# A change to a kernel

A Trainium2 kernel in raw Bass. Each change is traced through the code before it is run; then its result is given, and at the end why.

## The inputs

From the reference program:

~~~python
kernel_name = 'mk_adaln_attn_ffn_d1_seqx_r4_6fad38'
~~~

The reference program's inputs, by name, type and shape:

~~~text
x: float32 [64, 64, 512]
itok_B_0_7: int32 [64]
fside_8xS_0: float32 [8, 64]
itok_B_0_6: int32 [64]
L0_cond_weights: float32 [8, 64, 64]
L0_attn_WA: float32 [512, 256]
L0_attn_bA: float32 [256]
L0_attn_WB: float32 [256, 64]
L0_attn_bB: float32 [64]
L0_attn_WC: float32 [256, 1024]
L0_attn_bC: float32 [1024]
L0_attn_WUQ: float32 [128, 2048]
L0_attn_WUK: float32 [128, 2048]
L0_attn_WUV: float32 [128, 2048]
L0_attn_WZ: float32 [2048, 512]
L0_attn_bZ: float32 [512]
L0_cond2_W: float32 [512, 512]
L0_cond2_A: float32 [8, 16, 512]
L0_cond2_Bm: float32 [8, 512, 16]
L0_cond2_scalings: float32 [8]
L0_ffn_Wg: float32 [512, 4]
L0_ffn_bg: float32 [4]
L0_ffn_W1: float32 [4, 512, 2048]
L0_ffn_W2: float32 [4, 2048, 512]
~~~

## The kernel

This version passes the check below. Parts that the changes do not touch are left out, as marked.

~~~python
from contextlib import ExitStack
import numpy as np
import concourse.bass as bass
from concourse import mybir
F32 = mybir.dt.float32
F32R = mybir.dt.float32r
BF16 = mybir.dt.bfloat16
I32 = mybir.dt.int32
U32 = mybir.dt.uint32
ALU = mybir.AluOpType
ACT = mybir.ActivationFunctionType
AX = mybir.AxisListType.X
# ... lines 13 to 18 stand in the diff
TC = T // P
GB = 8
NG = B // GB
GT = GB * C
NPAIR = GT // P
NU = NH // 2
NTOK = B * C
NT = NTOK // P
NE, HID = 4, 2048
CAP = NTOK // NE
NCH = CAP // P
HC = HID // P
BITS = 3
TRIALS = 30 // BITS
# ... lines 33 to 39 stand in the diff
def const_columns():
    def rope(feature, size):
        theta = np.exp(-(feature // 2).astype(np.float32) / np.float32(size)
                       * np.log(np.float32(10000.0))).astype(np.float32)
        angle = (np.arange(1, C + 1, dtype=np.float32)[None] * theta[:, None]).astype(np.float32)
        sign = np.where(feature % 2 == 0, -1.0, 1.0).astype(np.float32)[:, None]
        return np.cos(angle), np.sin(angle) * sign
    p = np.arange(P)
    pairs = [rope(u * P + p, DR * NH) for u in range(NU)]
# ... lines 49 to 55 stand in the diff
        "before": p[:, None] < p[None], "iota": np.broadcast_to(p[None], (P, P)), "adapter": p[:, None] // RANK,
        "tile": np.broadcast_to(np.arange(NT)[None], (P, NT)),
        "fold": p[:, None] % NE == np.arange(NE)[None],
        "trial": np.broadcast_to(trial.view(np.float32), (P, CANDS * TRIALS)),
    }
def const_table(name):
    columns = const_columns()
    return np.concatenate([columns[n] for n in TABLES[name]], 1).astype(np.float32)
# ... lines 64 to 70 left out
def spread_weights(nc, K, dve, g, batches):
    for j in batches:
        h, n = j % 2, j // 2
        rows = slice(h * C, (h + 1) * C)
        s = dve.value_load(K["subj"][0:1, bass.ds(g * GB + j, 1)], min_val=0, max_val=NSUB - 1)
        nc.vector.tensor_copy(K["wblk"][rows, n, rows], K["wsub"][rows, bass.ds(s, 1), :].squeeze(1)
                              ).then_inc(K.sems["wblk_ready"], 1)
def absorb_weights(nc, K, A, W):
    HG = NH // 4
    with ExitStack() as ctx:
        def sb(name, shape, dt=F32):
            return ctx.enter_context(nc.sbuf_tensor(name, shape, dt))
        def bank(name):
            return ctx.enter_context(nc.psum_tensor(name, [P, 512], F32))
        def sem(name):
            return ctx.enter_context(nc.semaphore(name))
        up = {n: sb(f"up_{n}", [P, NH * DH]) for n in "qkv"}
        wz_own = sb("wz_raw", [P, 2, NPAIR, T])
        wz = (K["stage"], K["x_res"], wz_own[:, 0, :, :], wz_own[:, 1, :, :])
# ... lines 90 to 95 stand in the diff
        bank_m = [bank(f"w_m{i}") for i in range(4)]
        consts_in = sem("consts_in")
        up_in = {n: sem(f"up{n}_in") for n in "qkv"}
        up_more = [sem(f"up_in{i}") for i in range(1, HG)]
        wz_in = [sem(f"wz_in{i}") for i in range(HG)]
        small_in, wa_in, wc_in = sem("small_in"), sem("wa_in"), sem("wc_in")
# ... lines 102 to 105 left out
        s_hi, s_lo = sem("w_s_hi"), sem("w_s_lo")
        sum_mm = sem("w_sum_mm")
        zeroed = sem("w_zeroed")
        block = ctx.enter_context(nc.Block())
        wz_d = A["WZ"].rearrange("(h d) n -> d h n", d=DH)
        @block.sync
        def _(sp):
            sp.dma_start(K["always"][:, :], A["always"]).then_inc(consts_in, 16)
# ... lines 114 to 124 left out
                if i == 1:
                    sp.dma_start(wc[:, :, :], A["WC"].rearrange("(c p) n -> p c n", p=P)).then_inc(wc_in, 16)
            x_first = A["x"].rearrange("(g n j) c t -> g (j c) n t", n=NPAIR, j=2)[0]
            sp.wait_ge(m_mm, 4)
            sp.dma_start(K["stage"][:, :, :], x_first).then_inc(K.sems["x_in"], 16)
# ... lines 130 to 152 stand in the diff
                    if i >= 2:
                        act.wait_ge(a_mm if n == "q" else m_mm, i - 1 if n == "q" else 4 * (i - 1))
                    nc.scalar.copy(upT[n][:, i % 2, :], bank_t[n][:, :]).then_inc(t_ev[n], 1)
            transposed(0)
            for i in range(HG):
                if i + 1 < HG:
                    transposed(i + 1)
                act.wait_ge(a_mm, i + 1)
                nc.scalar.copy(W["Ah"][:, 512 * i:512 * i + 512], bank_a[:, :]).then_inc(a_hi, 1)
                for j in range(4):
                    act.wait_ge(m_mm, 4 * i + j + 1)
                    nc.scalar.copy(W["Mh"][:, 4 * i + j, :], bank_m[j][:, :]).then_inc(m_hi, 1)
                if i == 1:
                    act.wait_ge(wa_in, 16)
                    nc.scalar.copy(W["WAh"][:, :, :], wa[:, :, :]).then_inc(s_hi, 1)
                    act.wait_ge(wc_in, 16)
                    nc.scalar.copy(W["WCh"][:, :, :], wc[:, :, :]).then_inc(s_hi, 1)
# ... lines 170 to 177 stand in the diff
                                    ALU.subtract).then_inc(s_lo, 1)
            pool.wait_ge(s_hi, 2)
            nc.gpsimd.tensor_tensor(W["WCl"][:, :, :], wc[:, :, :], W["WCh"][:, :, :].bitcast(F32),
                                    ALU.subtract).then_inc(s_lo, 1)
            pool.wait_ge(s_hi, 3)
# ... lines 183 to 188 stand in the diff
                dve.wait_ge(t_mm["k"], i + 1)
                if i >= 2:
                    dve.wait_ge(a_mm, i - 1)
                nc.vector.tensor_copy(upT["k"][:, i % 2, :], bank_t["k"][:, :]).then_inc(t_ev["k"], 1)
            transposed(0)
            for i in range(HG):
# ... lines 195 to 197 left out
                nc.vector.tensor_tensor(W["Al"][:, 512 * i:512 * i + 512], bank_a[:, :],
                                        W["Ah"][:, 512 * i:512 * i + 512].bitcast(F32),
                                        ALU.subtract).then_inc(a_lo, 1)
                for j in range(4):
                    h = 4 * i + j
                    dve.wait_ge(m_hi, h + 1)
                    nc.vector.tensor_tensor(W["Ml"][:, h, :], bank_m[j][:, :], W["Mh"][:, h, :].bitcast(F32),
# ... lines 205 to 213 stand in the diff
        @block.tensor
        def _(pe):
            def transposes(i):
                for n in "qkv":
                    if i >= 1:
# ... lines 219 to 222 left out
                    for j in range(4):
                        h = 4 * i + j
                        last = nc.tensor.transpose(bank_t[n][:, j * P:(j + 1) * P], up[n][:, h * P:(h + 1) * P],
                                                   K.parts["ident"])
                    last.then_inc(t_mm[n], 1)
            pe.wait_ge(consts_in, 16)
            transposes(0)
            for i in range(HG):
# ... lines 231 to 244 left out
                for j in range(4):
                    if i >= 1:
                        pe.wait_ge(m_lo, 4 * (i - 1) + j + 1)
                    nc.tensor.matmul(bank_m[j][:, :], upT["v"][:, s, j * P:(j + 1) * P], wz[i][:, j, :],
                                     start=True, stop=True).then_inc(m_mm, 1)
            pe.wait_ge(wa_in, 16)
            pe.wait_ge(t_ev["k"], HG)
            for i in range(2):
                for c in range(TC):
                    last = nc.tensor.matmul(bank_t["k"][:, 2 * i:2 * i + 2], wa[:, c, i * L:(i + 1) * L],
                                            K.parts["ones"][:, 0:2], start=c == 0, stop=c == TC - 1)
            last.then_inc(sum_mm, 1)
def lora_tiles(K):
    return (K["wblk"][:, :, :].rearrange("p n d -> p (n d)"),
            K["wsub"][:, :, :].rearrange("p n d -> p (n d)").rearrange("p (c n r) -> p c n r", c=TC, n=NADAPT))
HB = NH // 2
UB = NU // 2
STEPS = 2 * NPAIR
def attention(nc, K, A, W, out):
    with ExitStack() as ctx:
        def sb(name, shape, dt=F32):
            return ctx.enter_context(nc.sbuf_tensor(name, shape, dt))
        def bank(name):
            return ctx.enter_context(nc.psum_tensor(name, [P, 512], F32))
        def sem(name):
            return ctx.enter_context(nc.semaphore(name))
# ... lines 271 to 273 left out
        region = nc.sbuf_base
        kabs = sb("k_absorbed", [P, HB, GT])
        half_region = TC * GT * 4
        cond_h = nc.alloc_sbuf_tensor_at("cond_h", [P, TC, GT], F32R, offset=region)
        cond_l = nc.alloc_sbuf_tensor_at("cond_l", [P, TC, GT], F32R, offset=region + half_region)
        q32 = sb("q32", [P, GT])
        lat_h, lat_l = sb("lat_h", [P, 2, GT], F32R), sb("lat_l", [P, 2, GT], F32R)
        kv_tok = sb("kv_tok", [P, GB, L])
# ... lines 282 to 288 stand in the diff
        probT = sb("probT", [P, UB, P])
        mix_h = sb("mix_h", [P, 2, 2, UB, P], F32R)
        mix_l = sb("mix_l", [P, 2, 2, UB, P], F32R)
        kv32 = sb("kv32", [P, GT + C])
        assert nc.sbuf_base <= SMALL_AT
        lat32 = (kv32[:, 0:GT], q32[:, :])
        bank_p = [bank("bank_p0"), bank("bank_p1")]
        bank_s = ctx.enter_context(nc.psum_tensor("bank_s", [P, 2, 512], F32))
# ... lines 297 to 302 left out
        S.update((n, K.sems[n]) for n in ("x_in", "wblk_ready"))
        xres_in = K.xres_in
        x2_out = K.x2_out
        block = ctx.enter_context(nc.Block())
        x_d = A["x"].rearrange("(g n j) c t -> g (j c) n t", n=NPAIR, j=2)
        out_d = out.rearrange("(g n j) c t -> g (j c) n t", n=NPAIR, j=2)
        NR = NU + 1
# ... lines 310 to 343 left out
                    sp.wait_ge(x2_out[1], g * 32 + 32)
                    sp.dma_start(x_res[:, NPAIR - 1, :], x_d[g + 1, :, NPAIR - 1, :]).then_inc(xres_in[NPAIR - 1], 16)
            over_groups(sp, first, body)
        @block.gpsimd
        def _(pool):
# ... lines 349 to 356 stand in the diff
                nc.gpsimd.tensor_tensor(k_rope[:, :].rearrange("p (b t) -> p b t", b=GB),
                                        raw[:, 0, :].rearrange("p (b t) -> p b t", b=GB),
                                        K.parts["cosk"].unsqueeze(1).to_broadcast([P, GB, C]),
                                        ALU.mult).then_inc(S["cos_ev"], 1)
            def q_cos(g, u):
                pool.wait_ge(S["raw_ev"], g * NR + u + 2)
                cos = K.parts["cosq"][:, u * C:(u + 1) * C]
                nc.gpsimd.tensor_tensor(q_rope[:, u % UB, :].rearrange("p (b t) -> p b t", b=GB),
                                        raw[:, (u + 1) % 2, :].rearrange("p (b t) -> p b t", b=GB),
                                        cos.unsqueeze(1).to_broadcast([P, GB, C]), ALU.mult).then_inc(S["cos_ev"], 1)
            def gated(g, i):
                pool.wait_ge(S["inv_ev"], g * STEPS + i + 1)
                nc.gpsimd.tensor_tensor(prob[:, i % 2, :, :], prob[:, i % 2, :, :],
                                        rinv[:, :].unsqueeze(2).to_broadcast([P, HB, C]),
# ... lines 371 to 384 left out
            def body(g, more):
                gated(g, 2)
                residual_bias(g, 0)
                for u in range(UB, NU):
# ... lines 389 to 405 left out
        def _(act):
            def latent_bias(g):
                act.wait_ge(S["bias_mm"], g + 1)
                for i in range(2):
                    nc.scalar.activation(lat_bias[i][:, :], bank_p[0][:, :], ACT.Identity, bias=K["bA"][:, i:i + 1],
                                         scale=K["colsum"][:, i:i + 1]).then_inc(S["lb_ev"], 1)
            def cond_hi(g, c):
                act.wait_ge(S["cond_mm"], g * TC + c + 1)
                nc.scalar.copy(cond_h[:, c, :], bank_p[(c + 1) % 2][:, :]).then_inc(S["cond_hi"], 1)
            def latent_hi(g, i):
                act.wait_ge(S["lat_ev"], g * 2 + i + 1)
                nc.scalar.copy(lat_h[:, i, :], lat32[i]).then_inc(S["lat_hi"], 1)
            def kv_tokens(g, k):
                act.wait_ge(S["kvt_mm"], g * 2 + k + 1)
                nc.scalar.copy(kv_tok[:, 4 * k:4 * k + 4, :], bank_p[k][:, :].rearrange("p (n l) -> p n l", n=4)
                               ).then_inc(S["kvt_ev"], 1)
            def keys_raw(g):
                act.wait_ge(S["lat_ev"], g * 2 + 2)
                act.wait_ge(S["keys_mm"], g + 1)
                nc.scalar.activation(raw[:, 0, :], bank_p[1][:, :], ACT.Identity, bias=K["bB"][:, 0:1]
                                     ).then_inc(S["raw_ev"], 1)
            def q_raw(g, u):
                act.wait_ge(S["qr_mm"], g * NU + u + 1)
# ... lines 429 to 431 left out
                nc.scalar.activation(raw[:, (u + 1) % 2, :], bank_p[q_bank(u)][:, :], ACT.Identity, bias=K["bC"][:, u:u + 1]
                                     ).then_inc(S["raw_ev"], 1)
            def keys_absorbed(g, h):
                act.wait_ge(S["ka_mm"], g * NH + h + 1)
                nc.scalar.copy(kabs[:, h % HB, :], bank_p[key_bank(h)][:, :]).then_inc(S["ka_ev"], 1)
# ... lines 437 to 440 left out
            def prob_transposed(g, i):
                act.wait_ge(S["pt_mm"], g * STEPS + i + 1)
                nc.scalar.copy(probT[:, :, :], bank_t[:, :].rearrange("p (u q) -> p u q", u=UB)
                               ).then_inc(S["pt_ev"], 1)
            def mix_hi(g, i):
                for h in range(2):
                    act.wait_ge(S[("mix0_mm", "mix1_mm")[h]], g * STEPS + i + 1)
                    nc.scalar.copy(mix_h[:, i % 2, h, :, :], bank_m[h][:, :].rearrange("p (u q) -> p u q", u=UB)
# ... lines 449 to 465 left out
            def body(g, more):
# ... lines 467 to 473 left out
                for u in range(UB + 1, NU):
# ... lines 475 to 520 left out
        def _(dve):
            def cond_lo(g, c):
                dve.wait_ge(S["cond_hi"], g * TC + c + 1)
                nc.vector.tensor_tensor(cond_l[:, c, :], bank_p[(c + 1) % 2][:, :], cond_h[:, c, :].bitcast(F32),
                                        ALU.subtract).then_inc(S["cond_lo"], 1)
            def latent(g, i):
                dve.wait_ge(S["lb_ev"], g * 2 + 2)
                dve.wait_ge(S["lat_mm"], g * 2 + i + 1)
                nc.vector.tensor_tensor(lat32[i], bank_p[1 - i][:, :], lat_bias[i][:, :],
                                        ALU.add).then_inc(S["lat_ev"], 1)
            def wrap_keys(g):
                nc.vector.tensor_tensor(kv32[:, GT:GT + C], bank_p[1][:, 0:C], lat_bias[0][:, 0:C],
                                        ALU.add).then_inc(S["wrap_ev"], 1)
            def latent_lo(g, i):
                dve.wait_ge(S["lat_hi"], g * 2 + i + 1)
                nc.vector.tensor_tensor(lat_l[:, i, :], lat32[i], lat_h[:, i, :].bitcast(F32),
                                        ALU.subtract).then_inc(S["lat_lo"], 1)
            def turn(r, k, sin):
# ... lines 539 to 541 left out
                nc.vector.stream_shuffle(swapped[:, :], raw[:, k, :], [i ^ 1 for i in range(32)]
                                         ).then_inc(S["swap_ev"], 1)
                dve.wait_ge(S["swap_ev"], r + 1)
                v = swapped[:, :].rearrange("p (b t) -> p b t", b=GB)
                nc.vector.tensor_tensor(v, v, sin.unsqueeze(1).to_broadcast([P, GB, C]), ALU.mult
                                        ).then_inc(S["sin_ev"], 1)
                dve.wait_ge(S["sin_ev"], r + 1)
            def keys_rope(g):
                r = g * NR
                dve.wait_ge(S["lat_ev"], g * 2 + 2)
                turn(r, 0, K.parts["sink"])
                dve.wait_ge(S["cos_ev"], r + 1)
                nc.vector.tensor_tensor(k_rope[:, :], k_rope[:, :], swapped[:, :], ALU.add
                                        ).then_inc(S["rope_done"], 1)
            def queries_rope(g, u):
                r = g * NR + 1 + u
                turn(r, (u + 1) % 2, K.parts["sinq"][:, u * C:(u + 1) * C])
                dve.wait_ge(S["cos_ev"], r + 1)
                nc.vector.tensor_tensor(q_rope[:, u % UB, :], q_rope[:, u % UB, :], swapped[:, :], ALU.add
                                        ).then_inc(S["rope_done"], 1)
            def mix_lo(g, i):
                for h in range(2):
                    dve.wait_ge(S[("mix0_hi", "mix1_hi")[h]], g * STEPS + i + 1)
                    nc.vector.tensor_tensor(mix_l[:, i % 2, h, :, :], bank_m[h][:, :].rearrange("p (u q) -> p u q", u=UB),
                                            mix_h[:, i % 2, h, :, :].bitcast(F32), ALU.subtract
                                            ).then_inc(S[("mix0_lo", "mix1_lo")[h]], 1)
            def per_head(row):
                return row[:, :].unsqueeze(2).to_broadcast([P, HB, C])
            def less_max(g, i, first=False):
# ... lines 571 to 574 left out
                nc.vector.scalar_tensor_tensor(out=score[:, :, :].rearrange("p (h u) t -> p h (u t)", h=2),
                                               in0=bank_s[:, :, 0:UB * C], scalar=SCALE,
                                               in1=K.parts["mask"].unsqueeze(1).to_broadcast([P, 2, UB * C]),
# ... lines 578 to 581 left out
                nc.vector.tensor_tensor(score[:, :, :], score[:, :, :], per_head(rmax),
                                        ALU.subtract).then_inc(S["sub_ev"], 1)
# ... lines 584 to 673 left out
                x2_tile(g, 7)
            over_groups(dve, first, body)
        @block.tensor
        def _(pe):
            def bias_rows(g, first=False):
# ... lines 679 to 685 stand in the diff
                    pe.wait_ge(S["x_in"], g * 16 + 16)
                    pe.wait_ge(S["wblk_ready"], g * GB + GB)
                    if not first:
                        pe.wait_ge(S["ka_ev"], g * NH)
                elif c == 1:
# ... lines 691 to 693 left out
                for n in range(NPAIR):
                    last = nc.tensor.matmul(bank_p[(c + 1) % 2][:, n * P:(n + 1) * P], x_cond[:, n, c * P:(c + 1) * P],
                                            K["wblk"][:, n, :], start=True, stop=True)
                last.then_inc(S["cond_mm"], 1)
            def latent(g, i):
                if i == 0:
                    pe.wait_ge(S["cond_lo"], g * TC + TC)
                split_product(nc, bank_p[1 - i][:, :], [((W["WAh"][:, c, i * L:(i + 1) * L],
# ... lines 702 to 704 left out
            def kv_tokens(g):
                pe.wait_ge(S["wrap_ev"], g + 1)
                for k in range(2):
                    pe.wait_ge(S["ka_ev"], g * NH + HB - 1 + k)
                    for n in range(4):
                        b = 4 * k + n
                        last = nc.tensor.transpose(bank_p[k][:, n * P:(n + 1) * P], kv32[:, b * C:b * C + P],
                                                   K.parts["ident"])
                    last.then_inc(S["kvt_mm"], 1)
            def rope_keys(g):
                pe.wait_ge(S["lat_lo"], g * 2 + 2)
                pe.wait_ge(S["wrap_ev"], g + 1)
                split_product(nc, bank_p[1][:, :], [((W["WBh"][:, i, :, :].rearrange("p j d -> p (j d)"),
# ... lines 718 to 720 left out
            def q_rope_mm(g, u):
# ... lines 722 to 728 left out
                split_product(nc, bank_p[q_bank(u)][:, :], [((W["WCh"][:, i, cols], W["WCl"][:, i, cols]),
                                                         (lat_h[:, i, :], lat_l[:, i, :])) for i in range(2)]
                              ).then_inc(S["qr_mm"], 1)
            def keys_absorbed(g, h):
# ... lines 733 to 743 left out
                split_product(nc, bank_p[key_bank(h)][:, :], [((W["Ah"][:, cols], W["Al"][:, cols]),
                                                         (lat_h[:, 0, :], lat_l[:, 0, :]))]
                              ).then_inc(S["ka_mm"], 1)
            def scores(g, i, first=False):
# ... lines 748 to 753 left out
                half = [slice(j * C, (j + 1) * C) for j in range(2)]
                tok = [slice((2 * n + j) * C, (2 * n + j + 1) * C) for j in range(2)]
                for h in range(2):
                    for j in range(2):
                        nc.tensor.matmul(bank_s[half[j], h, 0:UB * C].rearrange("p (u t) -> p u t", u=UB), q32[:, tok[j]],
                                         kabs[:, :, tok[j]].rearrange("p (u h) t -> p h u t", h=2)[:, h, :, :],
                                         start=True, stop=False)
                for u in range(UB):
                    for h in range(2):
                        rows = slice(h * DR, (h + 1) * DR)
                        for j in range(2):
                            last = nc.tensor.matmul(bank_s[half[j], h, u * C:(u + 1) * C], q_rope[rows, u, tok[j]],
                                                    k_rope[rows, tok[j]], start=False, stop=u == UB - 1)
                last.then_inc(S["s_mm"], 1)
            def prob_transpose(g, i):
                pe.wait_ge(S["prob_ev"], g * STEPS + i + 1)
                pe.wait_ge(S["pt_ev"], g * STEPS + i)
                for u in range(UB):
                    last = nc.tensor.transpose(bank_t[:, u * P:(u + 1) * P],
                                               prob[:, i % 2, 2 * u:2 * u + 2, :].rearrange("p h k -> p (h k)"),
                                               K.parts["ident"])
                last.then_inc(S["pt_mm"], 1)
            def mix(g, i):
# ... lines 777 to 783 left out
                for j in range(2):
                    for h in range(2):
                        rows = slice(h * C, (h + 1) * C)
                        toks = slice(j * C, (j + 1) * C)
                        last[h] = nc.tensor.matmul(bank_m[h][:, :].rearrange("p (u q) -> p u q", u=UB)[:, :, toks],
                                                   kv_tok[rows, (2 * n + j - h) % GB, :], probT[rows, :, toks],
# ... lines 790 to 906 left out
CH = BT // P
# ... lines 908 to 921 left out
def routing(nc, K, A, x2, flat, R):
    with ExitStack() as ctx:
        def sb(name, shape, dt=F32):
            return ctx.enter_context(nc.sbuf_tensor(name, shape, dt))
        def bank(name):
            return ctx.enter_context(nc.psum_tensor(name, [P, 512], F32))
        def sem(name):
            return ctx.enter_context(nc.semaphore(name))
        NR = NADAPT * RANK
        EJ = NE * NT
        c = K.parts
        NV = 5
        w_raw = K["stage"]
        ROW = NT * NV * NCH // 2
# ... lines 936 to 941 left out
        logitT = sb("logitT", [2 * NE, GT])
        x_in_sb = (K["x_res"], K["rows"])
        HALF = TC * GT * 4
        half_at = {("h", 1): K["xh_at"] + HALF, ("l", 1): K["xl_at"] + HALF, ("h", 2): nc.sbuf_base}
        late_h = sb("xTh", [P, SLOTS - 2, TC, GT], F32R)
        half_at["h", 3] = half_at["h", 2] + HALF
        half_at["l", 2] = nc.sbuf_base
        late_l = sb("xTl", [P, SLOTS - 2, TC, GT], F32R)
        xTh = [K["xh"][:, k, :, :] for k in range(2)] + [late_h[:, k, :, :] for k in range(SLOTS - 2)]
        xTl = [K["xl"][:, k, :, :] for k in range(2)] + [late_l[:, k, :, :] for k in range(SLOTS - 2)]
        low32 = sb("low32", [NR, GT])
        lowh, lowl = sb("lowh", [NR, SLOTS, GT], F32R), sb("lowl", [NR, SLOTS, GT], F32R)
# ... lines 954 to 957 left out
        adapt, scal = sb("adapt", [P, B], I32), sb("scal", [P, 1])
        lora_sel = sb("lora_sel", [P, B])
# ... lines 960 to 967 left out
        ei = sb("ei", [P, NT, NE], I32)
        esum, einv = sb("esum", [P, NT]), sb("einv", [P, NT])
        gate, key = sb("gate", [P, NE, NT]), sb("key", [P, NE, NT])
        thr = sb("thr", [P, NE], I32)
        cand = sb("cand", [P, NE, CANDS], I32)
# ... lines 973 to 976 left out
        step_bits = sb("step_bits", [P, NE], I32)
# ... lines 978 to 985 left out
        pos = sb("pos", [P, NE, NT], I32)
        pos_lo, slot_lo, slot_hi = sb("pos_lo", [P, NE, NT], I32), sb("slot_lo", [P, NE, NT]), sb("slot_hi", [P, NE, NT])
# ... lines 988 to 992 left out
        lo_halves = [nc.alloc_sbuf_tensor_at(f"is_lo{slot}{half}", [P, 2, LQ, P], BF16, offset=half_at[half, slot])
                     for slot in (1, 2) for half in ("h", "l")]
        lo_free = (EARLY + 3) * NPAIR
        row = [nc.alloc_sbuf_tensor_at(f"row{e}", [P, NT, NV, NCH], BF16, offset=half_at["h", 3] + e * 4 * ROW)
# ... lines 997 to 1013 left out
        def _(sp):
            sp.dma_start(x_in_sb[1][:, :, :], x_d[group_of(1)]).then_inc(x_in[1], 16)
            with nc.allow_non_contiguous_dma(reason="small operands, once"):
                sp.dma_start(bg[:, :], A["bg"].partition_broadcast(P)).then_inc(S["a_in"], 16)
                sp.dma_start(adapt[:, :], A["adapt"].partition_broadcast(P)).then_inc(S["a_in"], 16)
                for n in range(NADAPT):
                    sp.dma_start(scal[n * RANK:(n + 1) * RANK, :],
                                 A["scalings"][n:n + 1].partition_broadcast(RANK)).then_inc(S["a_in"], 16)
# ... lines 1022 to 1047 left out
        def _(act):
            def copy(out, bk, ready, count, done):
                act.wait_ge(S[ready], count)
                nc.scalar.copy(out, bk).then_inc(S[done], 1)
# ... lines 1052 to 1056 left out
            def front(g):
# ... lines 1058 to 1063 left out
                nc.scalar.copy(lowh[:, s, :], low32[:, :]).then_inc(S["low_hi"], 1)
            def back_tile(n):
# ... lines 1066 to 1068 left out
                nc.scalar.copy(flat_sb[:, n % 4, :], bank_f[n % 2][:, :]).then_inc(S["fl_ev"], 1)
# ... lines 1070 to 1088 left out
        def _(dve):
# ... lines 1090 to 1095 left out
            def low_part(out, bk, hi, ready, count, done):
                dve.wait_ge(S[ready], count)
                v.tensor_tensor(out, bk, hi.bitcast(F32), ALU.subtract).then_inc(S[done], 1)
# ... lines 1099 to 1101 left out
            def front(g):
# ... lines 1103 to 1116 left out
                v.tensor_tensor(lowl[:, s, :], low32[:, :], lowh[:, s, :].bitcast(F32),
                                ALU.subtract).then_inc(S["low_lo"], 1)
            def logits_out(g):
                dve.wait_ge(S["lg_mm"], g + 1)
                v.tensor_tensor(logit[:, group_of(g) * NPAIR:(group_of(g) + 1) * NPAIR, :],
                                bank_l[:, 0:NPAIR * NE].rearrange("p (t e) -> p t e", e=NE),
                                bg[:, :].unsqueeze(1).to_broadcast([P, NPAIR, NE]), ALU.add).then_inc(S["lg_ev"], 1)
# ... lines 1124 to 1171 left out
                lambda: v.tensor_copy(ones_b[:, :], c["ones"]),
                lambda: v.tensor_copy(before_b[:, :], c["before"]),
# ... lines 1174 to 1180 left out
                lambda: v.tensor_copy(val[:, :, :, 1], c["part"].unsqueeze(2).to_broadcast([P, NE, NT])),
# ... lines 1182 to 1258 left out
        def _(pe):
            ident = c["ident"]
# ... lines 1261 to 1307 left out
            def logitsT(g):
# ... lines 1309 to 1313 left out
                parts = [(xTh[s][:, i, :], xTl[s][:, i, :]) for i in range(TC)] + [(lowh[:, s, :], lowl[:, s, :])]
# ... lines 1315 to 1350 left out
                nc.tensor.matmul(bank_l[:, 0:NE * CANDS], c["ones"], hit[:, :, :].rearrange("p e c -> p (e c)"),
                                 start=True, stop=True).then_inc(S["count_mm"], 1)
# ... lines 1353 to 1389 left out
def experts(nc, K, A, out, flat, R):
    with ExitStack() as ctx:
        def sb(name, shape, dt=F32):
            return ctx.enter_context(nc.sbuf_tensor(name, shape, dt))
        def bank(name):
            return ctx.enter_context(nc.psum_tensor(name, [P, 512], F32))
        def sem(name):
            return ctx.enter_context(nc.semaphore(name))
# ... lines 1398 to 1471 left out
        def _(pool):
            def w1_low(n, k, b, pair, chunk):
                pool.wait_ge(S["w1_hi"], n + 1)
                nc.gpsimd.tensor_tensor(w1l[:, k, :, :], w1_at(pair, chunk), w1h[:, k, :, :].bitcast(F32),
                                        ALU.subtract).then_inc(S["w1_lo"], 1)
            def w2_low(n, k, b, pair, chunk):
                pool.wait_ge(S["w2_hi"], n + 1)
                nc.gpsimd.tensor_tensor(w2l[:, k, :], w2_at(pair, chunk), w2h[:, k, :].bitcast(F32),
                                        ALU.subtract).then_inc(S["w2_lo"], 1)
# ... lines 1481 to 1489 left out
            def gather(b):
                pool.wait_ge(S["index_in"], b)
                take_waits(b, 0)
                for c in range(CH):
                    pool.indirect_dma_start(rows[:, c, :], None, flat,
                                            bass.IndirectOffsetOnAxis(ap=tok_in[:, c:c + 1], axis=0)
                                            ).then_inc(S["rows_in"], 16)
            def scatter(b, chunks):
# ... lines 1498 to 1501 left out
                for c in chunks:
                    pool.indirect_dma_start(out_rows, bass.IndirectOffsetOnAxis(ap=tok_out[:, c:c + 1], axis=0),
# ... lines 1504 to 1515 left out
            def body(b, more):
# ... lines 1517 to 1523 left out
                else:
# ... lines 1525 to 1530 left out
                    for c in range(CH):
                        pool.wait_ge(S["y_ev"], b * CH + c + 1)
                        pool.indirect_dma_start(out_rows, bass.IndirectOffsetOnAxis(ap=tok_out[:, c:c + 1], axis=0),
# ... lines 1534 to 1537 left out
        def _(act):
            def w1_high(n, k, b, pair, chunk):
                w_arrived(act, b, pair)
                nc.scalar.copy(w1h[:, k, :, :], w1_at(pair, chunk)).then_inc(S["w1_hi"], 1)
            def w2_high(n, k, b, pair, chunk):
                w_arrived(act, b, pair)
                nc.scalar.copy(w2h[:, k, :], w2_at(pair, chunk)).then_inc(S["w2_hi"], 1)
# ... lines 1545 to 1556 left out
            def x_high(b):
                for i in range(TC):
                    act.wait_ge(S["xt_mm"], (b - 1) * TC + i + 1)
                    nc.scalar.copy(xh[:, b % 2, i, :], bank_x[i % 2][:, :]).then_inc(S["xt_hi"], 1)
            def gated(b):
                act.wait_ge(S["y_mm"], b * HC + HC + Y0)
                out_free(act, b)
                for c in (0, 2):
                    nc.scalar.activation(y_sb[:, c, :], bank_y[c][:, :], ACT.Copy,
                                         scale=R["gate"][:, bass.ds(b * CH + c, 1)]).then_inc(S["y_ev"], 1)
# ... lines 1567 to 1572 left out
            def held(b):
# ... lines 1574 to 1584 left out
                for c in range(CH):
                    act.wait_ge(S["y_mm"], END - HELD + Y0 + c + 1)
                    nc.scalar.activation(y_sb[:, c, :], bank_y[c][:, :], ACT.Copy,
                                         scale=R["gate"][:, bass.ds(b * CH + c, 1)]).then_inc(S["y_ev"], 1)
# ... lines 1589 to 1603 left out
        def _(dve):
            def one(n, k, w1=None, w2=None):
# ... lines 1606 to 1610 left out
                nc.vector.tensor_tensor(hl[:, k, :], hid[:, k, :], hh[:, k, :].bitcast(F32),
                                        ALU.subtract).then_inc(S["h_lo"], 1)
            def index_in(b):
                nc.vector.tensor_copy(tok_in[:, :], R["token"][:, bass.ds(b * CH, CH)]).then_inc(S["index_in"], 1)
            def x_low(b):
                for i in range(TC):
                    dve.wait_ge(S["xt_hi"], (b - 1) * TC + i + 1)
                    nc.vector.tensor_tensor(xl[:, b % 2, i, :], bank_x[i % 2][:, :], xh[:, b % 2, i, :].bitcast(F32),
                                            ALU.subtract).then_inc(S["xt_lo"], 1)
            def gated(b):
                dve.wait_ge(S["y_mm"], b * HC + HC + Y0)
                for c in (1, 3):
                    nc.vector.tensor_scalar(y_sb[:, c, :], bank_y[c][:, :], R["gate"][:, bass.ds(b * CH + c, 1)],
# ... lines 1624 to 1627 left out
            def body(b, more):
# ... lines 1629 to 1635 left out
                nc.vector.tensor_copy(tok_out[:, :], R["token"][:, bass.ds(b * CH, CH)]).then_inc(S["index_out"], 1)
# ... lines 1637 to 1648 left out
        def _(pe):
# ... lines 1650 to 1677 left out
            def x_transposes(b, i):
                pe.wait_ge(S["rows_in"], b * CH * 16)
                for c in range(CH):
                    last = nc.tensor.transpose(bank_x[i % 2][:, c * P:(c + 1) * P], rows[:, c, i * P:(i + 1) * P],
                                               K.parts["ident"])
# ... lines 1683 to 1722 left out
def align(nc, ctx, name):
    short = -(-(-nc.sbuf_base // 32) * 32) % LINE
    if short:
        ctx.enter_context(nc.sbuf_tensor(f"pad_{name}", [1, short // 4], F32))
def load_table(nc, ctx, K, name):
    K[name] = ctx.enter_context(nc.sbuf_tensor(f"table_{name}", [P, sum(TABLES[name].values())], F32))
    at = 0
    for part, width in TABLES[name].items():
        K.parts[part] = K[name][:, at:at + width]
        at += width
def block_program(nc, A, out):
    with ExitStack() as ctx:
        K = Kept()
        K.parts = {}
        load_table(nc, ctx, K, "column")
# ... lines 1738 to 1745 stand in the diff
        K.xres_in = [ctx.enter_context(nc.semaphore(f"xres_in{t}")) for t in range(NPAIR)]
        K.x2_out = [ctx.enter_context(nc.semaphore(f"x2_out{k}")) for k in range(2)]
        for name, shape in (("x_res", [P, NPAIR, T]), ("wsub", [P, NSUB, C]), ("wblk", [P, NPAIR, P])):
            K[name] = ctx.enter_context(nc.sbuf_tensor(name, shape, F32))
        with ExitStack() as early:
            def eb(name, shape, dt=F32):
                return early.enter_context(nc.sbuf_tensor(name, shape, dt))
            load_table(nc, early, K, "attend")
            K.update(bZ=eb("bZ", [P, T]), k_rope=eb("k_rope", [P, GT]))
            W = dict(WAh=eb("WAh", [P, TC, 2 * L], F32R), WAl=eb("WAl", [P, TC, 2 * L], F32R),
                     WCh=eb("WCh", [P, 2, DR * NH], F32R), WCl=eb("WCl", [P, 2, DR * NH], F32R),
                     WBh=eb("WBh", [P, 2, 2, DR], F32R), WBl=eb("WBl", [P, 2, 2, DR], F32R),
# ... lines 1758 to 1766 stand in the diff
        flat = nc.dram_tensor("flat_dram", (NTOK, T), F32, kind="Internal").ap()
        R = dict(token=ctx.enter_context(nc.sbuf_tensor("slot_token", [P, NE * NCH], I32)),
                 gate=ctx.enter_context(nc.sbuf_tensor("slot_gate", [P, NE * NCH], F32)))
        align(nc, ctx, "late")
        K["rows"] = ctx.enter_context(nc.sbuf_tensor("rows", [P, CH, T], F32))
        for name in ("xh", "xl"):
            K[name + "_at"] = nc.sbuf_base
            K[name] = ctx.enter_context(nc.sbuf_tensor(name, [P, 2, TC, BT], F32R))
# ... lines 1775 to 1777 left out
_INS = {'x': 'x', 'subj': 'itok_B_0_7', 'fside': 'fside_8xS_0', 'adapt': 'itok_B_0_6', 'cond_weights': 'L0_cond_weights',
        'WA': 'L0_attn_WA', 'bA': 'L0_attn_bA', 'WB': 'L0_attn_WB', 'bB': 'L0_attn_bB', 'WC': 'L0_attn_WC',
        'bC': 'L0_attn_bC', 'WUQ': 'L0_attn_WUQ', 'WUK': 'L0_attn_WUK', 'WUV': 'L0_attn_WUV', 'WZ': 'L0_attn_WZ',
        'bZ': 'L0_attn_bZ', 'W': 'L0_cond2_W', 'A': 'L0_cond2_A', 'Bm': 'L0_cond2_Bm',
        'scalings': 'L0_cond2_scalings', 'Wg': 'L0_ffn_Wg', 'bg': 'L0_ffn_bg', 'W1': 'L0_ffn_W1', 'W2': 'L0_ffn_W2'}
def kernel(**inputs):
# ... lines 1784 to 1786 left out
    arrays = {f"in_{short}_dram": np.ascontiguousarray(inputs[name]) for short, name in _INS.items()}
    arrays.update({f"in_{name}_dram": const_table(name) for name in TABLES})
    args = {name[3:-5]: nc.dram_tensor(name, a.shape, mybir.dt.from_np(a.dtype), kind="ExternalInput").ap()
            for name, a in arrays.items()}
    out = nc.dram_tensor("out_0_dram", (B, C, T), F32, kind="ExternalOutput").ap()
# ... lines 1792 to 1794 left out
~~~

## The check

Each version is built for the chip and then run in the instruction-level simulator with its race detector on. The run must end, and the outputs must be finite and agree with the reference within bounds. A version can fail by a data race, a semaphore race, a deadlock, NaN or inf, wrong values, a read of memory that it has not written, or a refusal by the build. The simulator fills memory that was never written with NaN and refuses most reads of bytes that still belong to an earlier tile. The race detector takes semaphore waits and drains, with what follows from them, as order. Queue order serves between TensorE's matmuls and transposes, except in the row-tile case below; on another engine it does not order a compute instruction's write after an earlier compute instruction's read, whatever the distance. It also counts as data races, when nothing orders them, two engines on one PSUM bank and 32-partition quadrant, reads included; two matmuls from different row tiles of one tiling mode into one bank and quadrant; and two Pool instructions in which different Q7 cores both read or both write the same 16 partitions, the cores being counted from each operand's start partition. A wait on an engine's compute instruction covers its earlier compute instructions. Most reads of SBUF or PSUM bytes last written under another tensor's name are refused, padding included.

## Change 1, to the kernel above

~~~diff
--- before.py
+++ after.py
@@ -13,6 +13,7 @@
 P = 128
 B, C, T = 64, 64, 512
 NSUB, NADAPT, RANK = 8, 8, 16
+LOW = 32
 NH, DH, DR, L = 16, 128, 64, 128
 SCALE = float(np.float32((DH + DR) ** -0.5))
 MASKED = -1.0e30
@@ -33,7 +34,7 @@
 CANDS = 2 ** BITS - 1
 TABLES = {
     "always": {"ident": P, "ones": P},
-    "column": {"part": 1},
+    "column": {"part": 1, "row": 1},
     "attend": {"mask": NU // 2 * C, "cosq": NU * C, "sinq": NU * C, "cosk": C, "sink": C},
     "route": {"before": P, "iota": P, "adapter": 1, "tile": NT, "fold": NE, "trial": CANDS * TRIALS},
 }
@@ -49,7 +50,7 @@
     cosk, sink = rope(p % DR, DR)
     trial = np.array([c << (BITS * (TRIALS - 1 - i)) for i in range(TRIALS) for c in range(1, CANDS + 1)], np.int32)
     return {
-        "ident": np.eye(P), "ones": np.ones((P, P)), "part": p[:, None],
+        "ident": np.eye(P), "ones": np.ones((P, P)), "part": p[:, None], "row": p[:, None] % LOW,
         "mask": np.tile(np.where(np.arange(C)[None] <= (p % C)[:, None], 0.0, MASKED), (1, NU // 2)),
         "cosq": np.concatenate([c for c, _ in pairs], 1), "sinq": np.concatenate([s for _, s in pairs], 1),
         "cosk": cosk, "sink": sink,
@@ -90,6 +91,7 @@
         wa = sb("wa_raw", [P, TC, 2 * L])
         wc = sb("wc_raw", [P, 2, DR * NH])
         wb = sb("wb_raw", [P, 2, DR])
+        fside = sb("fside_raw", [2 * LOW, C])
         upT = {n: sb(f"upT_{n}", [P, 2, 512]) for n in "qkv"}
         bank_t = {n: bank(f"w_t{n}") for n in "qkv"}
         bank_a = bank("w_a")
@@ -130,23 +132,25 @@
             sp.wait_ge(m_mm, 8)
             for t in range(NPAIR):
                 sp.dma_start(K["x_res"][:, t, :], x_first[:, t, :]).then_inc(K.xres_in[t], 16)
-        SMALL = 16 * 12
+        SMALL = 16 * 13
         @block.scalar
         def _(act):
             with nc.allow_non_contiguous_dma(reason="a few small vectors, once"):
-                act.dma_start(K["subj"][:, :], A["subj"].partition_broadcast(NSUB)).then_inc(small_in, 16)
+                act.dma_start(K["subj"][:, :], A["subj"].partition_broadcast(2 * LOW)).then_inc(small_in, 16)
                 for h in range(2):
                     act.dma_start(K["bB"][h * DR:(h + 1) * DR, :],
                                   A["bB"].rearrange("(p o) -> p o", o=1)).then_inc(small_in, 16)
                     act.dma_start(K["wsub"][h * C:(h + 1) * C, :, :],
                                   A["cond_weights"].rearrange("n c d -> c n d")).then_inc(small_in, 16)
-                act.dma_start(K["fside"][:, :], A["fside"]).then_inc(small_in, 16)
                 act.dma_start(wb[:, :, :], A["WB"].rearrange("(c p) n -> p c n", p=P)).then_inc(small_in, 16)
                 act.dma_start(K["bA"][:, :], A["bA"].rearrange("(c p) -> p c", p=P)).then_inc(small_in, 16)
                 act.dma_start(K["bC"][:, :], A["bC"].rearrange("(c p) -> p c", p=P)).then_inc(small_in, 16)
                 act.dma_start(K["bZ"][:, :], A["bZ"].partition_broadcast(P)).then_inc(small_in, 16)
                 act.dma_start(K["attend"][:, :], A["attend"]).then_inc(small_in, 16)
                 act.dma_start(K["column"][:, :], A["column"]).then_inc(small_in, 16)
+                act.wait_ge(zeroed, 1)
+                for h in range(2):
+                    act.dma_start(fside[h * LOW:h * LOW + NSUB, :], A["fside"]).then_inc(small_in, 16)
             def transposed(i):
                 for n in "qv":
                     act.wait_ge(t_mm[n], i + 1)
@@ -170,8 +174,12 @@
             act.wait_ge(small_in, SMALL)
             nc.scalar.copy(W["WBh"][:, :, :, :],
                            wb[:, :, :].unsqueeze(2).to_broadcast([P, 2, 2, DR])).then_inc(s_hi, 1)
+            nc.scalar.copy(K["fside"][:, :], fside[:, :]).then_inc(s_hi, 1)
+            act.wait_ge(consts_in, 16)
+            nc.scalar.copy(K["ones"][:, :], K.parts["ones"]).then_inc(s_hi, 1)
         @block.gpsimd
         def _(pool):
+            nc.gpsimd.memset(fside[:, :], 0.0).then_inc(zeroed, 1)
             nc.gpsimd.memset(K["wblk"][:, :, :], 0.0).then_inc(zeroed, 1)
             pool.wait_ge(s_hi, 1)
             nc.gpsimd.tensor_tensor(W["WAl"][:, :, :], wa[:, :, :], W["WAh"][:, :, :].bitcast(F32),
@@ -183,6 +191,9 @@
             nc.gpsimd.tensor_tensor(W["WBl"][:, :, :, :],
                                     wb[:, :, :].unsqueeze(2).to_broadcast([P, 2, 2, DR]),
                                     W["WBh"][:, :, :, :].bitcast(F32), ALU.subtract).then_inc(s_lo, 1)
+            pool.wait_ge(s_hi, 4)
+            nc.gpsimd.tensor_tensor(K["fside"][LOW:2 * LOW, :], fside[LOW:2 * LOW, :],
+                                    K["fside"][LOW:2 * LOW, :].bitcast(F32), ALU.subtract).then_inc(s_lo, 1)
         @block.vector
         def _(dve):
             def transposed(i):
@@ -205,9 +216,9 @@
                                             ALU.subtract).then_inc(m_lo, 1)
                 if i == 2:
                     dve.wait_ge(small_in, SMALL)
-                    nc.vector.tensor_scalar(K["sel"][:, :], K["subj"][:, :], K.parts["part"][0:NSUB, :], None,
+                    nc.vector.tensor_scalar(K["sel"][:, :], K["subj"][:, :], K.parts["row"][0:2 * LOW, :], None,
                                             ALU.is_equal).then_inc(zeroed, 1)
-                    dve.wait_ge(zeroed, 2)
+                    dve.wait_ge(zeroed, 3)
                     spread_weights(nc, K, dve, 0, range(GB))
             dve.wait_ge(sum_mm, 1)
             nc.vector.tensor_copy(K["colsum"][:, :], bank_t["k"][:, 0:4].rearrange("p (i two) -> p i two", two=2)[:, :, 0])
@@ -282,7 +293,7 @@
         q_rope = sb("q_rope", [P, UB, GT])
         raw, swapped = sb("rope_raw", [P, 2, GT]), sb("rope_swapped", [P, GT])
         lat_bias = (raw[:, 0, :], swapped)
-        bias_sel = swapped[0:NSUB, :].rearrange("n (b d) -> n b d", b=GB)
+        bias_sel = nc.alloc_sbuf_tensor_at("bias_sel", [2 * LOW, GB, C], F32R, offset=nc.sbuf_base - GT * 4)
         score = sb("score", [P, HB, C])
         prob = sb("prob", [P, 2, HB, C])
         rmax, rsum, rinv, wait_here = K["rmax"], K["rsum"], K["rinv"], K["here"]
@@ -349,8 +360,8 @@
             def bias_rows(g):
                 pool.wait_ge(S["rope_done"], g * NR)
                 nc.gpsimd.tensor_tensor(bias_sel[:, :, :],
-                                        K["sel"][:, bass.ds(g * GB, GB)].unsqueeze(2).to_broadcast([NSUB, GB, C]),
-                                        K["fside"][:, :].unsqueeze(1).to_broadcast([NSUB, GB, C]),
+                                        K["sel"][:, bass.ds(g * GB, GB)].unsqueeze(2).to_broadcast([2 * LOW, GB, C]),
+                                        K["fside"][:, :].bitcast(F32).unsqueeze(1).to_broadcast([2 * LOW, GB, C]),
                                         ALU.mult).then_inc(S["bias_sel_ready"], 1)
             def keys_cos(g):
                 pool.wait_ge(S["raw_ev"], g * NR + 1)
@@ -679,7 +690,7 @@
                 pe.wait_ge(S["bias_sel_ready"], g + 1)
                 if not first:
                     pe.wait_ge(S["ka_ev"], g * NH - 1)
-                nc.tensor.matmul(bank_p[0][:, :], K.parts["ones"][0:NSUB, :], bias_sel[:, :, :].rearrange("n b d -> n (b d)"),
+                nc.tensor.matmul(bank_p[0][:, :], K["ones"][0:2 * LOW, :], bias_sel[:, :, :].rearrange("n b d -> n (b d)"),
                                  start=True, stop=True).then_inc(S["bias_mm"], 1)
             def cond(g, c, first=False):
                 if c == 0:
@@ -1738,8 +1749,9 @@
         for name, shape in (("wg", [P, TC, NE]), ("bias", [P, 5])):
             K[name] = ctx.enter_context(nc.sbuf_tensor(name, shape, F32))
         K.update(bA=K["bias"][:, 0:2], bB=K["bias"][:, 2:3], colsum=K["bias"][:, 3:5])
-        K["subj"] = ctx.enter_context(nc.sbuf_tensor("subj", [NSUB, B], I32))
+        K["subj"] = ctx.enter_context(nc.sbuf_tensor("subj", [2 * LOW, B], I32))
         align(nc, ctx, "front")
+        K["ones"] = nc.alloc_sbuf_tensor_at("ones_rounded", [P, P], F32R, offset=nc.sbuf_base + P * 4)
         load_table(nc, ctx, K, "always")
         K["stage"] = ctx.enter_context(nc.sbuf_tensor("stage", [P, NPAIR, T], F32))
         K.sems = {n: ctx.enter_context(nc.semaphore(n)) for n in ("x_in", "wblk_ready", "w_in", "pair0_in", "rows_in")}
@@ -1758,9 +1770,9 @@
                      Ah=eb("Ah", [P, NH * L], F32R), Al=eb("Al", [P, NH * L], F32R),
                      Mh=eb("Mh", [P, NH, T], F32R), Ml=eb("Ml", [P, NH, T], F32R))
             at = SMALL_AT
-            for name, shape in (("fside", [NSUB, C]), ("sel", [NSUB, B]), ("bC", [P, NU]),
+            for name, shape in (("fside", [2 * LOW, C]), ("sel", [2 * LOW, B]), ("bC", [P, NU]),
                                 ("rmax", [P, HB]), ("rsum", [P, HB]), ("rinv", [P, HB]), ("here", [1, 1])):
-                K[name] = nc.alloc_sbuf_tensor_at(name, shape, F32, offset=at)
+                K[name] = nc.alloc_sbuf_tensor_at(name, shape, F32R if name == "fside" else F32, offset=at)
                 at += -(-shape[1] * 4 // 32) * 32
             absorb_weights(nc, K, A, W)
             attention(nc, K, A, W, out)
~~~

### Trace

1. Hunks, in order.
- `LOW = 32`; table "column" gains `row` = p % 32.
- New `fside_raw` [64, 64] F32 in `absorb_weights`.
- `SMALL` goes to 208; `subj` is broadcast to 64 rows; two `fside` DMAs move behind a wait on `zeroed`.
- ACT gains copies into `K["fside"]` and into `K["ones"]`, each incrementing `s_hi`.
- Pool gains a memset of `fside`, a wait `s_hi` 4, and a subtract on partitions 32..63.
- DVE computes `sel` on 64 rows from `row`; its wait on `zeroed` goes to 3.
- `bias_sel` becomes its own F32R tensor over the last GT*4 bytes, those of `swapped`.
- Pool `bias_rows` uses 64 rows; the PE bias matmul reads `K["ones"]` and `bias_sel`, K = 64.
- `subj` has 64 rows; `ones_rounded` F32R lies at `sbuf_base + 512`, ahead of `load_table(..., "always")`.
- `fside` and `sel` in the small area have 64 rows, `fside` as F32R.

2. Does `small_in` reach 208? `subj` 1, two passes of `bB` and `wsub` 4, then `wb`, `bA`, `bC`, `bZ`, `attend`, `column` 6, and `fside` 2. That is 13 DMAs, 13*16 = 208. The count agrees.

3. Semaphore `zeroed`. Pool memset of `fside` gives 1, Pool memset of `wblk` gives 2, DVE `sel` gives 3. Could the DVE increment meet ACT's wait for 1? `sel` follows `dve.wait_ge(small_in, SMALL)`, and that total includes the `fside` DMAs issued after ACT's wait. So the DVE increment always comes later. Only Pool's first memset meets 1, since Pool's second comes behind it. DVE's wait for 3 needs all three. No cycle forms, because Pool's first memset waits for nothing.

4. Are all 64 rows of `fside_raw` written before they are read? The memset covers [0:64]. The DMAs overwrite rows 0..7 and 32..39 after `act.wait_ge(zeroed, 1)`. ACT's copy of all 64 rows follows the full 208. The bytes belong to one name, `fside_raw`, so this is sound.

5. Semaphore `s_hi`: WAh 1, WCh 2, WBh 3, fside 4, ones 5. Pool's `pool.wait_ge(s_hi, 4)` orders ACT's write of `K["fside"]` before the low-part subtraction. Pool reads partitions 32..63 of `fside_raw` and `K["fside"]`, starting at 32 in both, and writes the same 32..63. Each Q7 core keeps its own 16 partitions, and neither operand is in PSUM. Rows 0..31 hold the rounded part and rows 32..63 the remainder, which is the intended split.

6. `sel`: row p compares `subj` with p % 32. Rows 0..7 and 32..39 can match a subject in 0..7; rows 8..31 and 40..63 never match and give 0 against zeroed rows of `fside`. The K = 64 matmul with ones thus adds high plus low. The values hold. `value_load` still reads row 0 of `subj`.

7. `bias_sel`: is it really over `swapped`? `raw, swapped = ...` is the last `sb` before it, with no alignment between, and GT*4 = 2048 bytes per partition matches `swapped`'s [P, 512] F32. Pool writes under `bias_sel` and PE reads under `bias_sel`. `latent_bias` writes `lat_bias[1]`, which is `swapped`, after `bias_mm`, over all 128 rows, before DVE reads it. Pool's earlier `rope_done` wait is unchanged. The alias is consistent.

8. The bias matmul has F32R in both operands, starting at partition 0, K = 64, N = 512 fp32, one bank. By the Trainium skill's page on PSUM one matmul output fits one bank; 512 columns do.

9. `ones_rounded`: `align(nc, ctx, "front")` comes before both, so table "always" starts at `sbuf_base`; `ident` takes 512 bytes and `ones` the next 512. So `K["ones"]` and `K.parts["ones"]` are the same bytes under two names. ACT's `nc.scalar.copy(K["ones"][:, :], K.parts["ones"])` rewrites them in place. Its waits are `small_in` 208 and `consts_in` 16, plus what ACT waited on earlier.

10. Who else reads those bytes in this block? PE's tail does: `nc.tensor.matmul(bank_t["k"][:, 2 * i:2 * i + 2], wa[...], K.parts["ones"][:, 0:2], ...)`, TC = 4 chunks by 2, so eight matmuls, then `last.then_inc(sum_mm, 1)`. Is ACT's write ordered behind these reads? ACT's latest PE waits are `a_mm` 4 and, for i = 3, j = 3, `m_mm` 16. The 16th `m_mm` increment belongs to the matmul just before PE's tail. Nothing on ACT waits for `sum_mm`; only `dve.wait_ge(sum_mm, 1)` does. `x_in` and DVE's `a_lo`/`m_lo` do not reach ACT in the printed tail either.

11. Is there the reverse order, PE's reads behind ACT's copy? PE waits on `wa_in` 16 and `t_ev["k"]` 4. The latter is incremented by DVE. Nothing on PE waits for `s_hi` 5. After `m_mm` 16, PE runs eight short matmuls while ACT runs the last Mh copy, WBh, fside, then ones. The two overlap or nearly touch, and no wait separates them in either direction. ACT writes columns 0..127 of ones while PE reads columns 0..1: a write against a read of the same SBUF bytes, unordered on every schedule. That both hold the value 1.0 does not supply an order.

12. A second consequence sits later. Routing reads `c["ones"]`, which is `K.parts["ones"]` under the table's name: `v.tensor_copy(ones_b[:, :], c["ones"])` and the count matmul. The bytes were last written as `ones_rounded`, so the read would be refused. The printed lines show no rewrite of the table. If ACT's copy lands before PE's tail, that same refusal could appear in step 10's matmuls.

13. Space: `fside_raw` adds 256 bytes per partition in the absorb phase, `row` 4 bytes. `subj` and the small area keep their per-partition sizes, as allocation is per partition. Growth is small; the total cannot be formed from the printed lines.

14. Weighing: counts, splits and the `bias_sel` alias hold. The fault met first is the unordered ACT write of `ones` against PE's colsum matmuls in the first block, present whatever the timing. The foreign-name read in routing is also certain but comes much later; it comes first only if ACT's copy overtakes PE's tail and the name check speaks before the race check. The forecast is a data race.

Verdict before the run: it fails with a data race (chance of passing: 4 in 100).

### Result

The version read memory that it had not written, or went out of bounds.

~~~text
RuntimeError: Attempt to read data for sbuf tensor table_always (id: 11) accessed memory that's potentially conflicting with
  - ones_rounded_49 (line 1754, 
~~~

## Trying a fix

Step 12 found it: line 1754 is `ones_rounded_49`, over `table_always` (id 11); the cut message leaves open which reader. Supplied without space: ACT waits for `sum_mm`, later readers take the new name. Step 5 missed Pool's start-32 subtract, which shifts cores against `WBl`; it gets a wait.

~~~diff
--- before.py
+++ after.py
@@ -177,4 +177,5 @@
             nc.scalar.copy(K["fside"][:, :], fside[:, :]).then_inc(s_hi, 1)
             act.wait_ge(consts_in, 16)
+            act.wait_ge(sum_mm, 1)
             nc.scalar.copy(K["ones"][:, :], K.parts["ones"]).then_inc(s_hi, 1)
         @block.gpsimd
@@ -193,4 +194,5 @@
                                     W["WBh"][:, :, :, :].bitcast(F32), ALU.subtract).then_inc(s_lo, 1)
             pool.wait_ge(s_hi, 4)
+            pool.wait_ge(s_lo, 3)
             nc.gpsimd.tensor_tensor(K["fside"][LOW:2 * LOW, :], fside[LOW:2 * LOW, :],
                                     K["fside"][LOW:2 * LOW, :].bitcast(F32), ALU.subtract).then_inc(s_lo, 1)
@@ -1776,4 +1778,5 @@
                 at += -(-shape[1] * 4 // 32) * 32
             absorb_weights(nc, K, A, W)
+            K.parts["ones"] = K["ones"][:, :].bitcast(F32)
             attention(nc, K, A, W, out)
         flat = nc.dram_tensor("flat_dram", (NTOK, T), F32, kind="Internal").ap()
~~~

PE's column sums now read the table before ACT rewrites it, and routing reads the bytes as `ones_rounded`, with value 1.0. PE's tail needs nothing from ACT's tail, so the wait closes no cycle. `s_lo` reaches 3 before the start-32 subtract, which no longer shares partitions with a running Pool instruction. Space is unchanged. A left-out reader of the whole `always` table, or another hidden fault, remains the main risk; passing is favoured. Chance of passing: 80 in 100.

The patched version passed the check.

The run confirms the three edits together, in the simulator and not on a chip; none was tested alone, so the need for `pool.wait_ge(s_lo, 3)` is unproven. The patch removes the refused read: the printed readers after `absorb_weights` use the name that wrote the bytes, and `sum_mm` orders ACT's write behind PE's reads. The new name changes no address and no value, so that line by itself only satisfies the check, while the two waits add order. For readers in left-out lines there is only the passing run. It gives up ACT's copy running beside PE's column sums. All of change 1 stays, the shared bytes included.

## Why change 1 failed

The rule is the check's own: most reads of bytes last written under another tensor's name are refused. Before the change the `ones` columns had one name, under which the DMA wrote them and every printed reader took them, and no printed line wrote them again. This in-place copy keeps the value 1.0 but changes the name, so every reader that can come after it must use the new one until the bytes are written again under the old.

On a chip the name does not exist. The copy puts 1.0 over 1.0, so by the code's values the reported fault should do no harm (not run).

The trace in hindsight. Step 14 went wrong. It ranked the race first and said the name fault comes first only if "ACT's copy overtakes PE's tail and the name check speaks before the race check"; that order was assumed, though the name fault was certain in routing. Step 12 had the real cause. The race of steps 10 and 11 is in the printed code but unreported; the patched version removes it with `act.wait_ge(sum_mm, 1)`.

Step 5 was false: "Each Q7 core keeps its own 16 partitions". The operands `[LOW:2 * LOW, :]` start at partition 32, so core 0 serves 32..47, while in the WBl subtraction just before, starting at 0, core 2 serves them. Both read and both write there, and the only wait between them, `pool.wait_ge(s_hi, 4)`, is on ACT and not on the WBl subtraction, which the check's stated rule counts as a data race, a real hazard on trn2. It was not reported here; the patched version adds `pool.wait_ge(s_lo, 3)`. Comparing the start partitions of neighbouring Pool instructions would have shown it.

To carry over. When a change lays a second tensor name over live bytes, list every later read of those bytes through the old name; one write of the bytes under the new name makes most of these reads a refusal until the bytes are written again under the old name. For a Pool compute instruction with an operand that starts at a partition other than 0, count the cores from that start and compare them with those of the Pool instructions that no wait orders against it.
